# A change to a kernel

A Trainium2 kernel in Tile for eight cores. Each change is traced through the code before it is run; then its result is given, and at the end why.

## The inputs

From the reference program:

~~~python
kernel_name = 'mk_xattn_ffn_d1_seqx_r8_09ea27'
~~~

The reference program's inputs, by name, type and shape, before any split over the cores:

~~~text
x: bfloat16 [16, 64, 256]
ctx_2048: bfloat16 [16, 64, 256]
L0_xattn_w: bfloat16 [256]
L0_xattn_u: bfloat16 [256]
L0_ffn_gate_w: bfloat16 [256, 32]
L0_ffn_w_gate: bfloat16 [32, 256, 96]
L0_ffn_w_up: bfloat16 [32, 256, 96]
L0_ffn_w_down: bfloat16 [32, 96, 256]
~~~

## The kernel

This version passes the check below.

~~~python
import numpy as np
import concourse.bass as bass
from concourse import mybir
ALU = mybir.AluOpType
AF = mybir.ActivationFunctionType
F32 = mybir.dt.float32
BF16 = mybir.dt.bfloat16
GROUP = [list(range(8))]
def input_shard_spec():
    b = (("core_a", "core_b", "hbm"), None, None)
    return {"x": b, "ctx_2048": b}
def kernel(tc, ins, outs):
    nc = tc.nc
    out = outs[0]
    sel_np = np.zeros((8, 8), np.float32)
    for p in range(8):
        sel_np[p, :p] = 1.0
    sel_dram = nc.inline_tensor(np.repeat(sel_np[:, None, :], 128, axis=1).reshape(8 * 128, 8), name="selt")
    pid = nc.sync.partition_id()
    with tc.sbuf_pool(name="sb", bufs=1) as sb, tc.psum_pool(name="ps", bufs=1) as ps:
        def S(shape, dt, name):
            return sb.tile(shape, dt, name=name)
        x_sb = S([128, 256], BF16, "x_sb")
        ctx_sb = S([128, 256], BF16, "ctx_sb")
        w_sb = S([128, 2], BF16, "w_sb")
        u_sb = S([128, 2], BF16, "u_sb")
        gw = S([128, 2, 32], BF16, "gw")
        wg = S([128, 2, 32, 96], BF16, "wg")
        wu = S([128, 2, 32, 96], BF16, "wu")
        wd = S([128, 24, 256], BF16, "wd")
        sel = S([128, 8], F32, "sel")
        nc.sync.dma_start(out=x_sb[:], in_=ins["x"][:, :, :].rearrange("b t c -> (b t) c"))
        nc.scalar.dma_start(out=ctx_sb[:], in_=ins["ctx_2048"][:, :, :].rearrange("b t c -> (b t) c"))
        nc.gpsimd.dma_start(out=w_sb[:], in_=ins["L0_xattn_w"][:].rearrange("(j p) -> p j", j=2))
        nc.gpsimd.dma_start(out=u_sb[:], in_=ins["L0_xattn_u"][:].rearrange("(j p) -> p j", j=2))
        nc.gpsimd.dma_start(out=gw[:], in_=ins["L0_ffn_gate_w"][:, :].rearrange("(j p) e -> p j e", j=2))
        for src, dst in (("L0_ffn_w_gate", wg), ("L0_ffn_w_up", wu)):
            for j in range(2):
                eng = nc.sync if j == 0 else nc.scalar
                eng.dma_start(out=dst[:, j, :, :], in_=ins[src][:, 128 * j:128 * j + 128, :].rearrange("e p i -> p e i"))
        nc.sync.dma_start(
            out=wd[:],
            in_=ins["L0_ffn_w_down"][:, :, :].rearrange("e i h -> (e i) h").rearrange("(p j) h -> p j h", j=24),
        )
        nc.sync.dma_start(out=sel[:], in_=sel_dram[bass.ds(pid * 128, 128), :])
        idf = S([128, 128], F32, "idf")
        idb = S([128, 128], BF16, "idb")
        sut = S([128, 128], BF16, "sut")
        one = S([128, 128], BF16, "one")
        selo = S([128, 8, 128], BF16, "selo")
        eps = S([128, 1], F32, "eps")
        nc.vector.memset(eps[:], 1e-5)
        nc.gpsimd.memset(idf[:], 1.0)
        nc.gpsimd.affine_select(out=idf[:], in_=idf[:], compare_op=ALU.is_equal, fill=0.0, base=0,
                                pattern=[[-1, 128]], channel_multiplier=1)
        nc.vector.tensor_copy(idb[:], idf[:])
        nc.gpsimd.memset(one[:], 1.0)
        nc.gpsimd.affine_select(out=sut[:], in_=one[:], compare_op=ALU.is_gt, fill=0.0, base=0,
                                pattern=[[1, 128]], channel_multiplier=-1)
        nc.gpsimd.tensor_copy(selo[:], sel[:].unsqueeze(2).to_broadcast([128, 8, 128]))
        wf = S([128, 2], F32, "wf")
        uf = S([128, 2], F32, "uf")
        nc.vector.tensor_copy(wf[:], w_sb[:])
        nc.vector.tensor_copy(uf[:], u_sb[:])
        Wt, O, SS, PQ = [], [], [], []
        for j in range(2):
            t = S([128, 2, 64], F32, f"Wt{j}")
            nc.gpsimd.memset(t[:], 0.0)
            nc.vector.tensor_scalar(out=t[:], in0=t[:], scalar1=wf[:, j:j + 1], scalar2=None, op0=ALU.add)
            nc.vector.memset(t[:, :, 0:1], -1e38)
            Wt.append(t)
            O.append(S([128, 128], F32, f"O{j}"))
            t = S([128, 2, 2, 64], F32, f"SS{j}")
            nc.gpsimd.memset(t[:, :, :, 0:1], 80.0)
            SS.append(t)
            t = S([128, 2, 130], BF16, f"PQ{j}")
            nc.gpsimd.memset(t[:, :, 0:2], 0.0)
            PQ.append(t)
        def layernorm(src, dst, tag):
            st = S([128, 6], F32, "st" + tag)
            mv = S([128, 2], F32, "mv" + tag)
            ln = S([128, 1], F32, "ln" + tag)
            rstd = S([128, 1], F32, "rs" + tag)
            nc.vector.bn_stats(st[:], src)
            nc.vector.bn_aggr(mv[:], st[:])
            nc.scalar.activation(ln[:], mv[:, 1:2], AF.Ln, bias=eps[:], scale=1.0)
            nc.scalar.activation(rstd[:], ln[:], AF.Exp, bias=0.0, scale=-0.5)
            nc.vector.tensor_scalar(out=dst, in0=src, scalar1=mv[:, 0:1], scalar2=rstd[:],
                                    op0=ALU.subtract, op1=ALU.mult)
        vps = ps.tile([128, 2, 128], BF16, name="vps", tag="misc", bufs=2)
        vT = S([128, 2, 128], BF16, "vT")
        for j in range(2):
            nc.tensor.transpose(vps[:, j, :], ctx_sb[:, 128 * j:128 * j + 128], idb[:])
        nc.scalar.copy(vT[:], vps[:])
        kn = S([128, 256], F32, "kn")
        layernorm(x_sb[:], kn[:], "1")
        kps = ps.tile([128, 2, 128], F32, name="kps", tag="misc", bufs=2)
        for j in range(2):
            nc.tensor.transpose(kps[:, j, :], kn[:, 128 * j:128 * j + 128], idf[:])
        x2p = ps.tile([128, 256], F32, name="x2p", tag="x2")
        nc.tensor.matmul(x2p[:], lhsT=idb[:], rhs=x_sb[:], start=True, stop=False)
        for j in range(2):
            k = kps[:, j, :]
            nc.vector.tensor_tensor_scan(out=O[j][:], data0=Wt[j][:].rearrange("p b t -> p (b t)"), data1=k,
                                         initial=-1e38, op0=ALU.add, op1=ALU.max)
            kk = k.rearrange("p (b t) -> p b t", b=2)
            oo = O[j][:].rearrange("p (b t) -> p b t", b=2)
            for i, (sc, op) in enumerate(((wf, ALU.subtract), (uf, ALU.add))):
                nc.vector.scalar_tensor_tensor(out=SS[j][:, i, :, 1:64], in0=kk[:, :, 1:64], scalar=sc[:, j:j + 1],
                                               in1=oo[:, :, 0:63], op0=op, op1=ALU.subtract)
            s2 = SS[j][:].rearrange("p i b t -> p i (b t)")
            A = S([128, 2, 128], F32, f"A{j}")
            E = S([128, 2, 128], F32, f"E{j}")
            nc.scalar.activation(A[:], s2, AF.Exp, bias=0.0, scale=-1.0)
            nc.scalar.activation(E[:], s2, AF.Exp, bias=0.0, scale=1.0)
            A2 = S([128, 128], F32, f"A2{j}")
            V2 = S([128, 2, 128], F32, f"V2{j}")
            A1 = S([128, 128], BF16, f"A1{j}")
            V1 = S([128, 2, 128], BF16, f"V1{j}")
            nc.vector.tensor_scalar(out=A2[:], in0=A[:, 0, :], scalar1=1.0, scalar2=None, op0=ALU.min)
            nc.vector.tensor_scalar(out=V2[:, 1, :], in0=E[:, 0, :], scalar1=1.0, scalar2=None, op0=ALU.min)
            nc.vector.scalar_tensor_tensor(out=V2[:, 0, :], in0=E[:, 0, :], scalar=1.0, in1=vT[:, j, :],
                                           op0=ALU.min, op1=ALU.mult)
            nc.gpsimd.tensor_scalar(out=A1[:], in0=A[:, 1, :], scalar1=1.0, scalar2=None, op0=ALU.min)
            nc.gpsimd.tensor_scalar(out=V1[:, 1, :], in0=E[:, 1, :], scalar1=1.0, scalar2=None, op0=ALU.min)
            nc.gpsimd.tensor_tensor(out=V1[:, 0, :], in0=V1[:, 1, :], in1=vT[:, j, :], op=ALU.mult)
            for i in (1, 0):
                nc.vector.tensor_tensor_scan(out=PQ[j][:, i, 2:130], data0=A2[:], data1=V2[:, i, :],
                                             initial=0.0, op0=ALU.mult, op1=ALU.add)
            M = S([128, 2, 128], BF16, f"M{j}")
            N = S([128, 2, 128], BF16, f"N{j}")
            nc.vector.tensor_tensor(out=M[:], in0=A1[:].unsqueeze(1).to_broadcast([128, 2, 128]),
                                    in1=PQ[j][:, :, 1:129], op=ALU.mult)
            nc.vector.tensor_tensor(out=N[:], in0=M[:], in1=V1[:], op=ALU.add)
            L = S([128, 128], F32, f"L{j}")
            R = S([128, 128], BF16, f"R{j}")
            Y = S([128, 128], BF16, f"Y{j}")
            nc.scalar.activation(L[:], N[:, 1, :], AF.Ln, bias=0.0, scale=1.0)
            nc.scalar.activation(R[:], L[:], AF.Exp, bias=0.0, scale=-1.0)
            nc.vector.tensor_tensor(out=Y[:], in0=N[:, 0, :], in1=R[:], op=ALU.mult)
            nc.tensor.matmul(x2p[:, 128 * j:128 * j + 128], lhsT=Y[:], rhs=idb[:], start=False, stop=(j == 1))
        h = S([128, 256], BF16, "h")
        x2 = S([128, 256], F32, "x2")
        layernorm(x2p[:], h[:], "2")
        nc.scalar.copy(x2[:], x2p[:])
        hps = ps.tile([128, 2, 128], BF16, name="hps", tag="misc", bufs=2)
        hT = S([128, 2, 128], BF16, "hT")
        for j in range(2):
            nc.tensor.transpose(hps[:, j, :], h[:, 128 * j:128 * j + 128], idb[:])
        nc.vector.tensor_copy(hT[:], hps[:])
        lps = ps.tile([128, 32], F32, name="lps", tag="misc", bufs=2)
        for j in range(2):
            nc.tensor.matmul(lps[:], lhsT=hT[:, j, :], rhs=gw[:, j, :], start=(j == 0), stop=(j == 1))
        lg = S([128, 32], F32, "lg")
        nc.vector.tensor_copy(lg[:], lps[:])
        m8 = S([128, 8], F32, "m8")
        rep = S([128, 32], F32, "rep")
        mask = S([128, 32], BF16, "mask")
        every = S([128, 8, 32], BF16, "every")
        nc.vector.max(m8[:], lg[:])
        nc.vector.match_replace(rep[:], m8[:], lg[:], -3e38)
        nc.vector.tensor_tensor(out=mask[:], in0=rep[:], in1=lg[:], op=ALU.not_equal)
        with tc.collective(replica_groups=GROUP, shared_outs=[every[:]], sems=1) as cc:
            (recv,) = cc.sems
            inc = cc.remote_dma_broadcast_einops(every[:], mask[:], remote_sem=recv, repeat="R p f -> S p R f")
            cc.wait_inc(recv, inc, acquire=[every[:]])
        nm = S([128, 1], F32, "nm")
        ex = S([128, 32], F32, "ex")
        em = S([128, 32], F32, "em")
        sm = S([128, 1], F32, "sm")
        rs = S([128, 1], F32, "rs")
        nc.vector.tensor_scalar(out=nm[:], in0=m8[:, 0:1], scalar1=-1.0, scalar2=None, op0=ALU.mult)
        nc.scalar.activation(ex[:], lg[:], AF.Exp, bias=nm[:], scale=1.0)
        nc.vector.scalar_tensor_tensor(out=em[:], in0=ex[:], scalar=1.0, in1=mask[:], op0=ALU.mult, op1=ALU.mult,
                                       accum_out=sm[:])
        nc.vector.reciprocal(rs[:], sm[:])
        pps = ps.tile([128, 32], F32, name="pps", tag="misc", bufs=2)
        nc.tensor.matmul(pps[:], lhsT=sut[:], rhs=mask[:], start=True, stop=False)
        for r in range(8):
            nc.tensor.matmul(pps[:], lhsT=selo[:, r, :], rhs=every[:, r, :], start=False, stop=(r == 7))
        cw = S([128, 32, 4], BF16, "cw")
        nc.vector.scalar_tensor_tensor(out=cw[:], in0=pps[:].unsqueeze(2).to_broadcast([128, 32, 4]), scalar=512.0,
                                       in1=em[:].unsqueeze(2).to_broadcast([128, 32, 4]),
                                       op0=ALU.is_lt, op1=ALU.mult)
        cps = ps.tile([128, 128], F32, name="cps", tag="misc", bufs=2)
        nc.tensor.matmul(cps[:], lhsT=cw[:].rearrange("p e q -> p (e q)"), rhs=idb[:], start=True, stop=True)
        cB = S([128, 128], BF16, "cB")
        nc.vector.tensor_copy(cB[:], cps[:])
        ops = ps.tile([128, 256], F32, name="ops", tag="o")
        for g in range(6):
            gp = ps.tile([128, 4, 128], F32, name="gp", tag="g", bufs=2)
            up = ps.tile([128, 4, 128], F32, name="up", tag="u", bufs=2)
            for dst, wt in ((gp, wg), (up, wu)):
                for q in range(4):
                    jj = 4 * g + q
                    for k in range(2):
                        wap = wt[:, k, :, :].rearrange("p e i -> p (e i)")[:, jj::24]
                        nc.tensor.matmul(dst[:, q, :], lhsT=wap, rhs=hT[:, k, :], start=(k == 0), stop=(k == 1))
            sg = sb.tile([128, 4, 128], BF16, name="sg", bufs=3)
            a0 = sb.tile([128, 4, 128], BF16, name="a0", bufs=6)
            a = sb.tile([128, 4, 128], BF16, name="a", bufs=6)
            nc.scalar.activation(sg[:], gp[:], AF.Silu)
            nc.vector.tensor_tensor(out=a0[:], in0=sg[:], in1=up[:], op=ALU.mult)
            nc.vector.tensor_tensor(out=a[:], in0=a0[:], in1=cB[:].unsqueeze(1).to_broadcast([128, 4, 128]), op=ALU.mult)
            for q in range(4):
                jj = 4 * g + q
                nc.tensor.matmul(ops[:], lhsT=a[:, q, :], rhs=wd[:, jj, :], start=(jj == 0), stop=(jj == 23))
        res = S([128, 256], BF16, "res")
        nc.vector.scalar_tensor_tensor(out=res[:], in0=ops[:], scalar=rs[:], in1=x2[:], op0=ALU.mult, op1=ALU.add)
        allr = S([128, 8, 256], BF16, "allr")
        with tc.collective(replica_groups=GROUP, shared_outs=[allr[:]], sems=1) as cc:
            (recv,) = cc.sems
            inc = cc.remote_dma_broadcast_einops(allr[:], res[:], remote_sem=recv, repeat="R p f -> S p R f")
            cc.wait_inc(recv, inc, acquire=[allr[:]])
        nc.sync.dma_start(out=out[:, :, :].rearrange("(r b) t c -> (b t) r c", r=8), in_=allr[:])
~~~

## The check

Each version is built for the chip and then run in the instruction-level simulator with its race detector on. The run must end, and the outputs must be finite and agree with the reference within bounds. A version can fail by a data race, a semaphore race, a deadlock, NaN or inf, wrong values, a read of memory that it has not written, or a refusal by the build. The simulator fills memory that was never written with NaN and refuses most reads of bytes that still belong to an earlier tile. Tile gives a tile its slot at its first write; tiles of one tag take their slots in the order in which the code first writes them, while other ready work may be reordered; a deadlock over slots is found when the kernel is built.

## Change 1, to the kernel above

~~~diff
--- before.py
+++ after.py
@@ -3,12 +3,14 @@
 from concourse import mybir
 ALU = mybir.AluOpType
 AF = mybir.ActivationFunctionType
+ENG = mybir.EngineType
 F32 = mybir.dt.float32
 BF16 = mybir.dt.bfloat16
 GROUP = [list(range(8))]
 def input_shard_spec():
-    b = (("core_a", "core_b", "hbm"), None, None)
-    return {"x": b, "ctx_2048": b}
+    cores = ("core_a", "core_b", "hbm")
+    s = (cores, None, None)
+    return {"x": s, "ctx_2048": s, "L0_ffn_w_gate": s, "L0_ffn_w_up": s}
 def kernel(tc, ins, outs):
     nc = tc.nc
     out = outs[0]
@@ -16,200 +18,278 @@
     for p in range(8):
         sel_np[p, :p] = 1.0
     sel_dram = nc.inline_tensor(np.repeat(sel_np[:, None, :], 128, axis=1).reshape(8 * 128, 8), name="selt")
-    pid = nc.sync.partition_id()
     with tc.sbuf_pool(name="sb", bufs=1) as sb, tc.psum_pool(name="ps", bufs=1) as ps:
-        def S(shape, dt, name):
-            return sb.tile(shape, dt, name=name)
-        x_sb = S([128, 256], BF16, "x_sb")
-        ctx_sb = S([128, 256], BF16, "ctx_sb")
-        w_sb = S([128, 2], BF16, "w_sb")
-        u_sb = S([128, 2], BF16, "u_sb")
-        gw = S([128, 2, 32], BF16, "gw")
-        wg = S([128, 2, 32, 96], BF16, "wg")
-        wu = S([128, 2, 32, 96], BF16, "wu")
-        wd = S([128, 24, 256], BF16, "wd")
-        sel = S([128, 8], F32, "sel")
-        nc.sync.dma_start(out=x_sb[:], in_=ins["x"][:, :, :].rearrange("b t c -> (b t) c"))
-        nc.scalar.dma_start(out=ctx_sb[:], in_=ins["ctx_2048"][:, :, :].rearrange("b t c -> (b t) c"))
-        nc.gpsimd.dma_start(out=w_sb[:], in_=ins["L0_xattn_w"][:].rearrange("(j p) -> p j", j=2))
-        nc.gpsimd.dma_start(out=u_sb[:], in_=ins["L0_xattn_u"][:].rearrange("(j p) -> p j", j=2))
-        nc.gpsimd.dma_start(out=gw[:], in_=ins["L0_ffn_gate_w"][:, :].rearrange("(j p) e -> p j e", j=2))
-        for src, dst in (("L0_ffn_w_gate", wg), ("L0_ffn_w_up", wu)):
-            for j in range(2):
-                eng = nc.sync if j == 0 else nc.scalar
-                eng.dma_start(out=dst[:, j, :, :], in_=ins[src][:, 128 * j:128 * j + 128, :].rearrange("e p i -> p e i"))
-        nc.sync.dma_start(
-            out=wd[:],
-            in_=ins["L0_ffn_w_down"][:, :, :].rearrange("e i h -> (e i) h").rearrange("(p j) h -> p j h", j=24),
-        )
-        nc.sync.dma_start(out=sel[:], in_=sel_dram[bass.ds(pid * 128, 128), :])
-        idf = S([128, 128], F32, "idf")
-        idb = S([128, 128], BF16, "idb")
-        sut = S([128, 128], BF16, "sut")
-        one = S([128, 128], BF16, "one")
-        selo = S([128, 8, 128], BF16, "selo")
-        eps = S([128, 1], F32, "eps")
-        nc.vector.memset(eps[:], 1e-5)
-        nc.gpsimd.memset(idf[:], 1.0)
-        nc.gpsimd.affine_select(out=idf[:], in_=idf[:], compare_op=ALU.is_equal, fill=0.0, base=0,
-                                pattern=[[-1, 128]], channel_multiplier=1)
-        nc.vector.tensor_copy(idb[:], idf[:])
-        nc.gpsimd.memset(one[:], 1.0)
-        nc.gpsimd.affine_select(out=sut[:], in_=one[:], compare_op=ALU.is_gt, fill=0.0, base=0,
-                                pattern=[[1, 128]], channel_multiplier=-1)
-        nc.gpsimd.tensor_copy(selo[:], sel[:].unsqueeze(2).to_broadcast([128, 8, 128]))
-        wf = S([128, 2], F32, "wf")
-        uf = S([128, 2], F32, "uf")
-        nc.vector.tensor_copy(wf[:], w_sb[:])
-        nc.vector.tensor_copy(uf[:], u_sb[:])
-        Wt, O, SS, PQ = [], [], [], []
-        for j in range(2):
-            t = S([128, 2, 64], F32, f"Wt{j}")
-            nc.gpsimd.memset(t[:], 0.0)
-            nc.vector.tensor_scalar(out=t[:], in0=t[:], scalar1=wf[:, j:j + 1], scalar2=None, op0=ALU.add)
-            nc.vector.memset(t[:, :, 0:1], -1e38)
-            Wt.append(t)
-            O.append(S([128, 128], F32, f"O{j}"))
-            t = S([128, 2, 2, 64], F32, f"SS{j}")
-            nc.gpsimd.memset(t[:, :, :, 0:1], 80.0)
-            SS.append(t)
-            t = S([128, 2, 130], BF16, f"PQ{j}")
-            nc.gpsimd.memset(t[:, :, 0:2], 0.0)
-            PQ.append(t)
-        def layernorm(src, dst, tag):
-            st = S([128, 6], F32, "st" + tag)
-            mv = S([128, 2], F32, "mv" + tag)
-            ln = S([128, 1], F32, "ln" + tag)
-            rstd = S([128, 1], F32, "rs" + tag)
-            nc.vector.bn_stats(st[:], src)
-            nc.vector.bn_aggr(mv[:], st[:])
-            nc.scalar.activation(ln[:], mv[:, 1:2], AF.Ln, bias=eps[:], scale=1.0)
-            nc.scalar.activation(rstd[:], ln[:], AF.Exp, bias=0.0, scale=-0.5)
-            nc.vector.tensor_scalar(out=dst, in0=src, scalar1=mv[:, 0:1], scalar2=rstd[:],
-                                    op0=ALU.subtract, op1=ALU.mult)
-        vps = ps.tile([128, 2, 128], BF16, name="vps", tag="misc", bufs=2)
-        vT = S([128, 2, 128], BF16, "vT")
-        for j in range(2):
-            nc.tensor.transpose(vps[:, j, :], ctx_sb[:, 128 * j:128 * j + 128], idb[:])
-        nc.scalar.copy(vT[:], vps[:])
-        kn = S([128, 256], F32, "kn")
-        layernorm(x_sb[:], kn[:], "1")
-        kps = ps.tile([128, 2, 128], F32, name="kps", tag="misc", bufs=2)
-        for j in range(2):
-            nc.tensor.transpose(kps[:, j, :], kn[:, 128 * j:128 * j + 128], idf[:])
-        x2p = ps.tile([128, 256], F32, name="x2p", tag="x2")
-        nc.tensor.matmul(x2p[:], lhsT=idb[:], rhs=x_sb[:], start=True, stop=False)
-        for j in range(2):
-            k = kps[:, j, :]
-            nc.vector.tensor_tensor_scan(out=O[j][:], data0=Wt[j][:].rearrange("p b t -> p (b t)"), data1=k,
-                                         initial=-1e38, op0=ALU.add, op1=ALU.max)
-            kk = k.rearrange("p (b t) -> p b t", b=2)
-            oo = O[j][:].rearrange("p (b t) -> p b t", b=2)
-            for i, (sc, op) in enumerate(((wf, ALU.subtract), (uf, ALU.add))):
-                nc.vector.scalar_tensor_tensor(out=SS[j][:, i, :, 1:64], in0=kk[:, :, 1:64], scalar=sc[:, j:j + 1],
-                                               in1=oo[:, :, 0:63], op0=op, op1=ALU.subtract)
-            s2 = SS[j][:].rearrange("p i b t -> p i (b t)")
-            A = S([128, 2, 128], F32, f"A{j}")
-            E = S([128, 2, 128], F32, f"E{j}")
-            nc.scalar.activation(A[:], s2, AF.Exp, bias=0.0, scale=-1.0)
-            nc.scalar.activation(E[:], s2, AF.Exp, bias=0.0, scale=1.0)
-            A2 = S([128, 128], F32, f"A2{j}")
-            V2 = S([128, 2, 128], F32, f"V2{j}")
-            A1 = S([128, 128], BF16, f"A1{j}")
-            V1 = S([128, 2, 128], BF16, f"V1{j}")
-            nc.vector.tensor_scalar(out=A2[:], in0=A[:, 0, :], scalar1=1.0, scalar2=None, op0=ALU.min)
-            nc.vector.tensor_scalar(out=V2[:, 1, :], in0=E[:, 0, :], scalar1=1.0, scalar2=None, op0=ALU.min)
-            nc.vector.scalar_tensor_tensor(out=V2[:, 0, :], in0=E[:, 0, :], scalar=1.0, in1=vT[:, j, :],
-                                           op0=ALU.min, op1=ALU.mult)
-            nc.gpsimd.tensor_scalar(out=A1[:], in0=A[:, 1, :], scalar1=1.0, scalar2=None, op0=ALU.min)
-            nc.gpsimd.tensor_scalar(out=V1[:, 1, :], in0=E[:, 1, :], scalar1=1.0, scalar2=None, op0=ALU.min)
-            nc.gpsimd.tensor_tensor(out=V1[:, 0, :], in0=V1[:, 1, :], in1=vT[:, j, :], op=ALU.mult)
-            for i in (1, 0):
-                nc.vector.tensor_tensor_scan(out=PQ[j][:, i, 2:130], data0=A2[:], data1=V2[:, i, :],
-                                             initial=0.0, op0=ALU.mult, op1=ALU.add)
-            M = S([128, 2, 128], BF16, f"M{j}")
-            N = S([128, 2, 128], BF16, f"N{j}")
-            nc.vector.tensor_tensor(out=M[:], in0=A1[:].unsqueeze(1).to_broadcast([128, 2, 128]),
-                                    in1=PQ[j][:, :, 1:129], op=ALU.mult)
-            nc.vector.tensor_tensor(out=N[:], in0=M[:], in1=V1[:], op=ALU.add)
-            L = S([128, 128], F32, f"L{j}")
-            R = S([128, 128], BF16, f"R{j}")
-            Y = S([128, 128], BF16, f"Y{j}")
-            nc.scalar.activation(L[:], N[:, 1, :], AF.Ln, bias=0.0, scale=1.0)
-            nc.scalar.activation(R[:], L[:], AF.Exp, bias=0.0, scale=-1.0)
-            nc.vector.tensor_tensor(out=Y[:], in0=N[:, 0, :], in1=R[:], op=ALU.mult)
-            nc.tensor.matmul(x2p[:, 128 * j:128 * j + 128], lhsT=Y[:], rhs=idb[:], start=False, stop=(j == 1))
-        h = S([128, 256], BF16, "h")
-        x2 = S([128, 256], F32, "x2")
-        layernorm(x2p[:], h[:], "2")
-        nc.scalar.copy(x2[:], x2p[:])
-        hps = ps.tile([128, 2, 128], BF16, name="hps", tag="misc", bufs=2)
-        hT = S([128, 2, 128], BF16, "hT")
-        for j in range(2):
-            nc.tensor.transpose(hps[:, j, :], h[:, 128 * j:128 * j + 128], idb[:])
-        nc.vector.tensor_copy(hT[:], hps[:])
-        lps = ps.tile([128, 32], F32, name="lps", tag="misc", bufs=2)
-        for j in range(2):
-            nc.tensor.matmul(lps[:], lhsT=hT[:, j, :], rhs=gw[:, j, :], start=(j == 0), stop=(j == 1))
-        lg = S([128, 32], F32, "lg")
-        nc.vector.tensor_copy(lg[:], lps[:])
-        m8 = S([128, 8], F32, "m8")
-        rep = S([128, 32], F32, "rep")
-        mask = S([128, 32], BF16, "mask")
-        every = S([128, 8, 32], BF16, "every")
-        nc.vector.max(m8[:], lg[:])
-        nc.vector.match_replace(rep[:], m8[:], lg[:], -3e38)
-        nc.vector.tensor_tensor(out=mask[:], in0=rep[:], in1=lg[:], op=ALU.not_equal)
-        with tc.collective(replica_groups=GROUP, shared_outs=[every[:]], sems=1) as cc:
-            (recv,) = cc.sems
-            inc = cc.remote_dma_broadcast_einops(every[:], mask[:], remote_sem=recv, repeat="R p f -> S p R f")
-            cc.wait_inc(recv, inc, acquire=[every[:]])
-        nm = S([128, 1], F32, "nm")
-        ex = S([128, 32], F32, "ex")
-        em = S([128, 32], F32, "em")
-        sm = S([128, 1], F32, "sm")
-        rs = S([128, 1], F32, "rs")
-        nc.vector.tensor_scalar(out=nm[:], in0=m8[:, 0:1], scalar1=-1.0, scalar2=None, op0=ALU.mult)
-        nc.scalar.activation(ex[:], lg[:], AF.Exp, bias=nm[:], scale=1.0)
-        nc.vector.scalar_tensor_tensor(out=em[:], in0=ex[:], scalar=1.0, in1=mask[:], op0=ALU.mult, op1=ALU.mult,
-                                       accum_out=sm[:])
-        nc.vector.reciprocal(rs[:], sm[:])
-        pps = ps.tile([128, 32], F32, name="pps", tag="misc", bufs=2)
-        nc.tensor.matmul(pps[:], lhsT=sut[:], rhs=mask[:], start=True, stop=False)
-        for r in range(8):
-            nc.tensor.matmul(pps[:], lhsT=selo[:, r, :], rhs=every[:, r, :], start=False, stop=(r == 7))
-        cw = S([128, 32, 4], BF16, "cw")
-        nc.vector.scalar_tensor_tensor(out=cw[:], in0=pps[:].unsqueeze(2).to_broadcast([128, 32, 4]), scalar=512.0,
-                                       in1=em[:].unsqueeze(2).to_broadcast([128, 32, 4]),
-                                       op0=ALU.is_lt, op1=ALU.mult)
-        cps = ps.tile([128, 128], F32, name="cps", tag="misc", bufs=2)
-        nc.tensor.matmul(cps[:], lhsT=cw[:].rearrange("p e q -> p (e q)"), rhs=idb[:], start=True, stop=True)
-        cB = S([128, 128], BF16, "cB")
-        nc.vector.tensor_copy(cB[:], cps[:])
-        ops = ps.tile([128, 256], F32, name="ops", tag="o")
-        for g in range(6):
-            gp = ps.tile([128, 4, 128], F32, name="gp", tag="g", bufs=2)
-            up = ps.tile([128, 4, 128], F32, name="up", tag="u", bufs=2)
-            for dst, wt in ((gp, wg), (up, wu)):
-                for q in range(4):
-                    jj = 4 * g + q
-                    for k in range(2):
-                        wap = wt[:, k, :, :].rearrange("p e i -> p (e i)")[:, jj::24]
-                        nc.tensor.matmul(dst[:, q, :], lhsT=wap, rhs=hT[:, k, :], start=(k == 0), stop=(k == 1))
-            sg = sb.tile([128, 4, 128], BF16, name="sg", bufs=3)
-            a0 = sb.tile([128, 4, 128], BF16, name="a0", bufs=6)
-            a = sb.tile([128, 4, 128], BF16, name="a", bufs=6)
-            nc.scalar.activation(sg[:], gp[:], AF.Silu)
-            nc.vector.tensor_tensor(out=a0[:], in0=sg[:], in1=up[:], op=ALU.mult)
-            nc.vector.tensor_tensor(out=a[:], in0=a0[:], in1=cB[:].unsqueeze(1).to_broadcast([128, 4, 128]), op=ALU.mult)
+        wh = [sb.tile([128, 4, 8, 192], BF16, name=f"wh{i}") for i in range(2)]
+        every = sb.tile([128, 8, 32], BF16, name="every")
+        allr = sb.tile([128, 8, 256], BF16, name="allr")
+        with tc.manual_schedule(engines={ENG.PE, ENG.Activation, ENG.DVE, ENG.Pool, ENG.SP}):
+            with tc.collective(replica_groups=GROUP, shared_outs=[wh[0][:], wh[1][:], every[:], allr[:]],
+                               sems=4) as cc:
+                body(tc, nc, ins, out, sel_dram, sb, ps, cc, wh, every, allr)
+def body(tc, nc, ins, out, sel_dram, sb, ps, cc, wh, every, allr):
+    def S(shape, dt, name):
+        return sb.tile(shape, dt, name=name)
+    def P(shape, dt, name, tag="misc", bufs=2):
+        return ps.tile(shape, dt, name=name, tag=tag, bufs=bufs)
+    V, A_, G, T, SP = nc.vector, nc.scalar, nc.gpsimd, nc.tensor, nc.sync
+    x_sb = S([128, 256], BF16, "x_sb")
+    ctx_sb = S([128, 256], BF16, "ctx_sb")
+    w_sb = S([128, 2], BF16, "w_sb")
+    u_sb = S([128, 2], BF16, "u_sb")
+    gw = S([128, 2, 32], BF16, "gw")
+    ws = [S([128, 2, 2, 4, 48], BF16, f"ws{i}") for i in range(2)]
+    wd = [S([128, 12, 256], BF16, f"wd{i}") for i in range(2)]
+    sel = S([128, 8], F32, "sel")
+    def load_shard(eng, src, gu, h):
+        for k in range(2):
+            eng.dma_start(out=ws[h][:, gu, k, :, :],
+                          in_=ins[src][:, 128 * k:128 * k + 128, 48 * h:48 * h + 48].rearrange("e p i -> p e i"))
+    def load_down(eng, h):
+        for q in range(4):
+            i0 = 48 * h + 12 * q
+            eng.dma_start(out=wd[h][q::4, :, :], in_=ins["L0_ffn_w_down"][:, i0:i0 + 12, :])
+    A_.dma_start(out=ctx_sb[:], in_=ins["ctx_2048"][:, :, :].rearrange("b t c -> (b t) c"))
+    SP.dma_start(out=x_sb[:], in_=ins["x"][:, :, :].rearrange("b t c -> (b t) c"))
+    load_shard(SP, "L0_ffn_w_gate", 0, 0)
+    load_shard(A_, "L0_ffn_w_up", 1, 0)
+    SP.dma_start(out=w_sb[:], in_=ins["L0_xattn_w"][:].rearrange("(j p) -> p j", j=2))
+    SP.dma_start(out=u_sb[:], in_=ins["L0_xattn_u"][:].rearrange("(j p) -> p j", j=2))
+    load_shard(SP, "L0_ffn_w_gate", 0, 1)
+    load_shard(SP, "L0_ffn_w_up", 1, 1)
+    SP.dma_start(out=gw[:], in_=ins["L0_ffn_gate_w"][:, :].rearrange("(j p) e -> p j e", j=2))
+    pid = SP.partition_id()
+    SP.dma_start(out=sel[:], in_=sel_dram[bass.ds(pid * 128, 128), :])
+    A_.preload_act_table_set("natural_log_exp_and_others")
+    z = S([128, 256], BF16, "z")
+    idf = S([128, 128], F32, "idf")
+    idb = S([128, 128], BF16, "idb")
+    sut = S([128, 128], BF16, "sut")
+    one = S([128, 128], BF16, "one")
+    selo = S([128, 8, 128], BF16, "selo")
+    eps = S([128, 1], F32, "eps")
+    V.memset(z[:], 0.0)
+    V.memset(eps[:], 1e-5)
+    G.memset(idf[:], 1.0)
+    G.affine_select(out=idf[:], in_=idf[:], compare_op=ALU.is_equal, fill=0.0, base=0,
+                    pattern=[[-1, 128]], channel_multiplier=1)
+    V.tensor_copy(idb[:], idf[:])
+    Wt, O, SS, PQ = [], [], [], []
+    for j in range(2):
+        Wt.append(S([128, 2, 64], F32, f"Wt{j}"))
+        O.append(S([128, 128], F32, f"O{j}"))
+        t = S([128, 2, 64], F32, f"SS{j}")
+        G.memset(t[:, :, 0:1], 1e30)
+        SS.append(t)
+        t = S([128, 2, 130], BF16, f"PQ{j}")
+        G.memset(t[:, :, 0:2], 0.0)
+        PQ.append(t)
+    G.memset(one[:], 1.0)
+    G.affine_select(out=sut[:], in_=one[:], compare_op=ALU.is_gt, fill=0.0, base=0,
+                    pattern=[[1, 128]], channel_multiplier=-1)
+    for j in range(2):
+        G.tensor_copy(Wt[j][:], w_sb[:, j:j + 1].unsqueeze(2).to_broadcast([128, 2, 64]))
+        G.memset(Wt[j][:, :, 0:1], -1e38)
+    uw = S([128, 2], F32, "uw")
+    nuw = S([128, 2], F32, "nuw")
+    G.tensor_tensor(out=uw[:], in0=u_sb[:], in1=w_sb[:], op=ALU.add)
+    G.tensor_scalar(out=nuw[:], in0=uw[:], scalar1=-1.0, scalar2=None, op0=ALU.mult)
+    incs = [None] * 2
+    sems = cc.sems
+    for h in range(2):
+        incs[h] = cc.remote_dma_broadcast_einops(
+            wh[h][:], ws[h][:].rearrange("p g k e i -> p (g k) (e i)"), remote_sem=sems[h],
+            repeat="R p a f -> S p a R f")
+        cc.wait_inc(sems[h], incs[h], acquire=[wh[h][:]])
+    ops = P([128, 256], F32, "ops", tag="o", bufs=1)
+    def warm(n):
+        for _ in range(n):
+            T.matmul(ops[:], lhsT=z[:, 0:128], rhs=z[:], start=True, stop=True)
+    class LN:
+        def __init__(self, src, tag):
+            self.src, self.tag = src, tag
+            self.st = S([128, 6], F32, "st" + tag)
+            self.mv = S([128, 2], F32, "mv" + tag)
+            self.ln = S([128, 1], F32, "ln" + tag)
+            self.rstd = S([128, 1], F32, "rs" + tag)
+        def stats(self):
+            V.bn_stats(self.st[:], self.src)
+            V.bn_aggr(self.mv[:], self.st[:])
+            A_.activation(self.ln[:], self.mv[:, 1:2], AF.Ln, bias=eps[:], scale=1.0)
+            A_.activation(self.rstd[:], self.ln[:], AF.Exp, bias=0.0, scale=-0.5)
+        def norm(self, dst, src):
+            V.tensor_scalar(out=dst, in0=src, scalar1=self.mv[:, 0:1], scalar2=self.rstd[:],
+                            op0=ALU.subtract, op1=ALU.mult)
+    cols = [slice(0, 128), slice(128, 256)]
+    ln1 = LN(x_sb[:], "1")
+    ln1.stats()
+    vps = P([128, 2, 128], BF16, "vps")
+    vT = S([128, 2, 128], BF16, "vT")
+    for j in range(2):
+        T.transpose(vps[:, j, :], ctx_sb[:, cols[j]], idb[:])
+    A_.copy(vT[:], vps[:])
+    kn = S([128, 256], F32, "kn")
+    ln1.norm(kn[:], x_sb[:])
+    kps = P([128, 2, 128], F32, "kps")
+    for j in range(2):
+        T.transpose(kps[:, j, :], kn[:, cols[j]], idf[:])
+    x2p = P([128, 256], F32, "x2p", tag="x2", bufs=1)
+    T.matmul(x2p[:], lhsT=idb[:], rhs=x_sb[:], start=True, stop=False)
+    def btv(ap):
+        return ap.rearrange("p (b t) -> p b t", b=2)
+    B = [S([128, 2, 128], F32, f"B{j}") for j in range(2)]
+    D = [S([128, 2, 128], F32, f"D{j}") for j in range(2)]
+    C = [S([128, 4, 128], BF16, f"C{j}") for j in range(2)]
+    V1 = [S([128, 128], BF16, f"V1{j}") for j in range(2)]
+    V2 = [S([128, 128], BF16, f"V2{j}") for j in range(2)]
+    M = [S([128, 2, 128], BF16, f"M{j}") for j in range(2)]
+    N = [S([128, 2, 128], BF16, f"N{j}") for j in range(2)]
+    L = [S([128, 128], F32, f"L{j}") for j in range(2)]
+    R = [S([128, 128], BF16, f"R{j}") for j in range(2)]
+    Y = [S([128, 128], BF16, f"Y{j}") for j in range(2)]
+    def scan_o(j):
+        V.tensor_tensor_scan(out=O[j][:], data0=Wt[j][:].rearrange("p b t -> p (b t)"), data1=kps[:, j, :],
+                             initial=-1e38, op0=ALU.add, op1=ALU.max)
+    def gap(j):
+        V.scalar_tensor_tensor(out=SS[j][:, :, 1:64], in0=btv(kps[:, j, :])[:, :, 1:64], scalar=w_sb[:, j:j + 1],
+                               in1=btv(O[j][:])[:, :, 0:63], op0=ALU.subtract, op1=ALU.subtract)
+    def args_w(j):
+        s = SS[j][:].rearrange("p b t -> p (b t)")
+        V.tensor_scalar(out=B[j][:, 0, :], in0=s, scalar1=-1.0, scalar2=0.0, op0=ALU.mult, op1=ALU.min)
+        V.tensor_scalar(out=B[j][:, 1, :], in0=s, scalar1=0.0, scalar2=None, op0=ALU.min)
+    def args_u(j, i):
+        s = SS[j][:].rearrange("p b t -> p (b t)")
+        sc, bias = ((1.0, uw), (-1.0, nuw))[i]
+        A_.activation(D[j][:, i, :], s, AF.Relu, bias=bias[:, j:j + 1], scale=sc)
+    def exp_w(j):
+        A_.activation(C[j][:, 0:2, :], B[j][:], AF.Exp, bias=0.0, scale=1.0)
+        G.tensor_tensor(out=V2[j][:], in0=C[j][:, 1, :], in1=vT[:, j, :], op=ALU.mult)
+    def exp_u(j):
+        A_.activation(C[j][:, 2:4, :], D[j][:], AF.Exp, bias=0.0, scale=-1.0)
+        G.tensor_tensor(out=V1[j][:], in0=C[j][:, 3, :], in1=vT[:, j, :], op=ALU.mult)
+    def scan_q(j):
+        V.tensor_tensor_scan(out=PQ[j][:, 1, 2:130], data0=C[j][:, 0, :], data1=C[j][:, 1, :],
+                             initial=0.0, op0=ALU.mult, op1=ALU.add)
+    def scan_p(j):
+        V.tensor_tensor_scan(out=PQ[j][:, 0, 2:130], data0=C[j][:, 0, :], data1=V2[j][:],
+                             initial=0.0, op0=ALU.mult, op1=ALU.add)
+    def mix(j):
+        V.tensor_tensor(out=M[j][:], in0=C[j][:, 2, :].unsqueeze(1).to_broadcast([128, 2, 128]),
+                        in1=PQ[j][:, :, 1:129], op=ALU.mult)
+        V.tensor_tensor(out=N[j][:, 1, :], in0=M[j][:, 1, :], in1=C[j][:, 3, :], op=ALU.add)
+        V.tensor_tensor(out=N[j][:, 0, :], in0=M[j][:, 0, :], in1=V1[j][:], op=ALU.add)
+        A_.activation(L[j][:], N[j][:, 1, :], AF.Ln, bias=0.0, scale=1.0)
+        A_.activation(R[j][:], L[j][:], AF.Exp, bias=0.0, scale=-1.0)
+    def fin(j):
+        V.tensor_tensor(out=Y[j][:], in0=N[j][:, 0, :], in1=R[j][:], op=ALU.mult)
+        T.matmul(x2p[:, cols[j]], lhsT=Y[j][:], rhs=idb[:], start=False, stop=(j == 1))
+    scan_o(0)
+    gap(0)
+    args_w(0)
+    args_u(0, 0)
+    exp_w(0)
+    scan_o(1)
+    gap(1)
+    args_w(1)
+    args_u(0, 1)
+    exp_w(1)
+    exp_u(0)
+    args_u(1, 0)
+    args_u(1, 1)
+    exp_u(1)
+    scan_q(0)
+    scan_p(0)
+    scan_q(1)
+    scan_p(1)
+    mix(0)
+    mix(1)
+    warm(14)
+    fin(0)
+    fin(1)
+    h = S([128, 256], BF16, "h")
+    x2 = S([128, 256], F32, "x2")
+    ln2 = LN(x2p[:], "2")
+    ln2.stats()
+    ln2.norm(h[:], x2p[:])
+    A_.copy(x2[:], x2p[:])
+    hps = P([128, 2, 128], BF16, "hps")
+    hT = S([128, 2, 128], BF16, "hT")
+    warm(6)
+    for j in range(2):
+        T.transpose(hps[:, j, :], h[:, cols[j]], idb[:])
+    V.tensor_copy(hT[:], hps[:])
+    lps = P([128, 32], F32, "lps")
+    for j in range(2):
+        T.matmul(lps[:], lhsT=hT[:, j, :], rhs=gw[:, j, :], start=(j == 0), stop=(j == 1))
+    m8 = S([128, 8], F32, "m8")
+    rep = S([128, 32], F32, "rep")
+    mask = S([128, 32], BF16, "mask")
+    nm = S([128, 1], F32, "nm")
+    ex = S([128, 32], F32, "ex")
+    em = S([128, 32], F32, "em")
+    sm = S([128, 1], F32, "sm")
+    rs = S([128, 1], F32, "rs")
+    V.max(m8[:], lps[:])
+    V.tensor_scalar(out=nm[:], in0=m8[:, 0:1], scalar1=-1.0, scalar2=None, op0=ALU.mult)
+    A_.activation(ex[:], lps[:], AF.Exp, bias=nm[:], scale=1.0)
+    V.match_replace(rep[:], m8[:], lps[:], -3e38)
+    V.tensor_tensor(out=mask[:], in0=rep[:], in1=lps[:], op=ALU.not_equal)
+    inc = cc.remote_dma_broadcast_einops(every[:], mask[:], remote_sem=sems[2], repeat="R p f -> S p R f")
+    cc.wait_inc(sems[2], inc, acquire=[every[:]])
+    G.tensor_copy(selo[:], sel[:].unsqueeze(2).to_broadcast([128, 8, 128]))
+    for i in range(2):
+        load_down(SP, i)
+    V.scalar_tensor_tensor(out=em[:], in0=ex[:], scalar=1.0, in1=mask[:], op0=ALU.mult, op1=ALU.mult,
+                           accum_out=sm[:])
+    V.reciprocal(rs[:], sm[:])
+    acts = []
+    def gate_up(g):
+        gp = P([128, 4, 128], F32, "gp", tag="g")
+        up = P([128, 4, 128], F32, "up", tag="u")
+        for gu, dst in ((0, gp), (1, up)):
             for q in range(4):
-                jj = 4 * g + q
-                nc.tensor.matmul(ops[:], lhsT=a[:, q, :], rhs=wd[:, jj, :], start=(jj == 0), stop=(jj == 23))
-        res = S([128, 256], BF16, "res")
-        nc.vector.scalar_tensor_tensor(out=res[:], in0=ops[:], scalar=rs[:], in1=x2[:], op0=ALU.mult, op1=ALU.add)
-        allr = S([128, 8, 256], BF16, "allr")
-        with tc.collective(replica_groups=GROUP, shared_outs=[allr[:]], sems=1) as cc:
-            (recv,) = cc.sems
-            inc = cc.remote_dma_broadcast_einops(allr[:], res[:], remote_sem=recv, repeat="R p f -> S p R f")
-            cc.wait_inc(recv, inc, acquire=[allr[:]])
-        nc.sync.dma_start(out=out[:, :, :].rearrange("(r b) t c -> (b t) r c", r=8), in_=allr[:])
+                hh, jj = divmod(4 * g + q, 12)
+                for k in range(2):
+                    wap = wh[hh][:, 2 * gu + k, :, :].rearrange("p r f -> p (r f)")[:, jj::12]
+                    T.matmul(dst[:, q, :], lhsT=wap, rhs=hT[:, k, :], start=(k == 0), stop=(k == 1))
+        sg = sb.tile([128, 4, 128], BF16, name="sg", bufs=3)
+        a0 = sb.tile([128, 4, 128], BF16, name="a0", bufs=6)
+        A_.activation(sg[:], gp[:], AF.Silu)
+        V.tensor_tensor(out=a0[:], in0=sg[:], in1=up[:], op=ALU.mult)
+        acts.append(a0)
+    a_s = {}
+    def scale(g):
+        a = sb.tile([128, 4, 128], BF16, name="a", bufs=6)
+        V.tensor_tensor(out=a[:], in0=acts[g][:], in1=cB[:].unsqueeze(1).to_broadcast([128, 4, 128]), op=ALU.mult)
+        a_s[g] = a
+    def down(g):
+        for q in range(4):
+            jj = 4 * g + q
+            hh, r = divmod(jj, 12)
+            T.matmul(ops[:], lhsT=a_s[g][:, q, :], rhs=wd[hh][:, r, :], start=(jj == 0), stop=(jj == 23))
+    for g in range(3):
+        gate_up(g)
+    pps = P([128, 32], F32, "pps")
+    T.matmul(pps[:], lhsT=sut[:], rhs=mask[:], start=True, stop=False)
+    for r in range(8):
+        T.matmul(pps[:], lhsT=selo[:, r, :], rhs=every[:, r, :], start=False, stop=(r == 7))
+    cw = S([128, 32, 4], BF16, "cw")
+    V.scalar_tensor_tensor(out=cw[:], in0=pps[:].unsqueeze(2).to_broadcast([128, 32, 4]), scalar=512.0,
+                           in1=em[:].unsqueeze(2).to_broadcast([128, 32, 4]), op0=ALU.is_lt, op1=ALU.mult)
+    cps = P([128, 128], F32, "cps")
+    T.matmul(cps[:], lhsT=cw[:].rearrange("p e q -> p (e q)"), rhs=idb[:], start=True, stop=True)
+    cB = S([128, 128], BF16, "cB")
+    V.tensor_copy(cB[:], cps[:])
+    gate_up(3)
+    scale(0)
+    gate_up(4)
+    scale(1)
+    gate_up(5)
+    for g in range(2, 6):
+        scale(g)
+    for g in range(6):
+        down(g)
+    res = S([128, 256], BF16, "res")
+    V.scalar_tensor_tensor(out=res[:], in0=ops[:], scalar=rs[:], in1=x2[:], op0=ALU.mult, op1=ALU.add)
+    inc = cc.remote_dma_broadcast_einops(allr[:], res[:], remote_sem=sems[3], repeat="R p f -> S p R f")
+    cc.wait_inc(sems[3], inc, acquire=[allr[:]])
+    SP.dma_start(out=out[:, :, :].rearrange("(r b) t c -> (b t) r c", r=8), in_=allr[:])
~~~

### Trace

1. The diff, hunk by hunk.
 - Header: an `ENG` alias. `L0_ffn_w_gate` and `L0_ffn_w_up` are now sharded on dim 0, 32/8 = 4 experts per core.
 - Kernel frame: `wh[0..1]`, `every` and `allr` sit in one collective with `sems=4`, inside `tc.manual_schedule` over five engines.
 - Loads: `ws[h]` shards and `wd[h]` halves replace `wg`, `wu`, `wd`.
 - Constants: `z` is new, `Wt` is a broadcast copy, `SS` has one plane filled with 1e30, and `uw`, `nuw` are new.
 - Weight gather: two broadcasts on `sems[0]`, `sems[1]`.
 - Attention: `B`, `D`, `C` in place of `A`, `E`, `A1`, `A2`; the j chains are interleaved; `warm` matmuls go into `ops`.
 - Router: reads `lps` directly; `sems[2]`.
 - FFN: indices over `wh`, `wd`; all `down` calls come last; `sems[3]`.

2. Weight index. `ws[h]` is [128, 2, 2, 4, 48]. The source rearrange "p (g k) (e i)" gives [128, 4, 192], and the gather puts core R at `wh[h][:, a, R, :]`. The flattened run is 8*192 = 1536, and the flat index is 48*E + i with E = 4R + e. The slice `[:, jj::12]` has 128 entries. Entry p is 12p + jj, so E = p // 4 and i = 12*(p % 4) + jj. p = 0: expert 0, i = jj. p = 5: 60 + jj, expert 1, i = 12 + jj. p = 127: 1524 + jj, expert 31, i = 36 + jj. The plane is `2 * gu + k`, which is the (g k) order.

3. Does `wd` use the same rows? `wd[h][q::4, :, :]` takes expert e at partition 4e + q, rows from `48 * h + 12 * q`. At p = 5 that is e = 1, q = 1, row 48h + 12 + r. This equals step 2. `divmod(4 * g + q, 12)` gives half 0 for g = 0..2 and half 1 for g = 3..5, in both `gate_up` and `down`. Four DMAs of 32 partitions cover all 128. The partition step is on the leading dim, the place where the Trainium skill's DMA page says the DGE takes partitions. `cw` as "(e q)" also yields 4e + q, so the routing weight matches.

4. Attention algebra. Now SS = k - w - O, and the former second plane is SS + (u + w), which is `uw`. `B` holds min(-s, 0) and min(s, 0), so `C[:, 0]`, `C[:, 1]` are min(exp(-s), 1) and min(exp(s), 1). `D[:, 0]` = relu(s + uw); its exp with scale -1 is min(exp(-s_u), 1). `D[:, 1]` = relu(-s - uw) gives min(exp(s_u), 1). All four former factors return.

5. Does 1e30 make inf or NaN? At t = 0 the arguments are -1e30 and 0, then relu values 1e30 and 0. The exps are 0, 1, 0, 1. No product of 0 and inf appears. The `O` scan starts at -1e38 + -1e38 = -2e38, within fp32; the second batch's first step also gets -1e38 and resets to k. The Ln argument at t = 0 is 1; later one of `C[:, 2]`, `C[:, 3]` is 1 and the previous Q is close to 1 or more, so it stays positive.

6. Precision: the decay `C[:, 0]` is now bf16 where `A2` was fp32, and a scan multiplies it over up to 64 steps. Is that a fault? The same rounded decay acts in numerator and denominator, so each weight moves by roughly a percent at worst and the normalised mean by less. The result is added to a residual that carries `x`. A near tie in the top 8 could flip, but the previous version also had bf16 `A1`, `N` and `h`. It remains a small risk.

7. Written before read. `SS` column 0 comes from `G.memset` and 1:64 from `gap`. `C` planes 0:2 come from `exp_w`, 2:4 from `exp_u`, before `scan_q` and `mix`. `PQ` columns 1:129 are memset column 1 plus scan output. `Wt` is a full copy, then column 0. `z` is memset before `warm`. `selo` is copied from the loaded `sel` before the `pps` matmuls. `cB` is assigned before the first `scale(0)` call, so the closure resolves. Rebinding `h` to a tile comes after the loops that use it as an index.

8. Operand legality. `w_sb[:, j:j + 1]` is a bf16 pointer scalar beside fp32 data; the Trainium skill's VectorE page lets a [P, 1] scalar keep its own dtype. `uw`, `nuw` are fp32 biases. `gap` has one PSUM input (`kps`) and one SBUF (`O`). `mask` has `rep` in SBUF and `lps` in PSUM. `match_replace` takes only `lps` from PSUM. Pool reads `C`, `vT`, `w_sb`, `u_sb`, `sel`, all SBUF. Nothing is refused here.

9. PSUM. Tags are misc 2, x2 1, o 1, g 2, u 2, which is 8 banks, full but not over. Misc order is vps, kps, hps, lps, pps, cps. `hps` reuses `vps` after `vT`; `lps` reuses `kps` after `gap(1)`; `pps` reuses `hps` after `hT`; `cps` reuses `lps` after `mask`. Each last reader precedes in program order. `ops` is rewritten by `warm` with `start=True`, and `down` at jj = 0 starts again, so the warm values vanish. `x2p` keeps one start over the bank and two accumulating writes.

10. Can `A_.activation(ex[:], lps[:]...)` collide with `V.match_replace` on the `lps` bank? Both read one bank and only tile tracking separates them. Tile orders any same-bank pair of engines within a tensor. Whether `manual_schedule` keeps that tracking is not printed, but the code has no hand-made waits for its many ordinary RAW edges either, so it plainly depends on automatic semaphores.

11. Deadlock under written order. Every consumer follows its producer in the text, so in-order engines make no RAW cycle. Pool may stall at `cc.wait_inc(sems[0], ...)`, but all `ws` loads on SP and ACT are issued before it and depend on nothing later. Send h = 1 may follow wait h = 0 on every core alike, so no core holds another's send. `gp`, `up` with two slots: `gate_up(2)` needs Silu(0) and `a0`(0), both earlier. `acts` use a0 6 of 6; `a` 6 of 6; sg cycles 3 after `a0`. `down` trailing therefore holds no slot anyone waits for.

12. Semaphores. Four distinct sems, one broadcast and one wait each; no increment can meet another's wait. `wh[h]`, `every` and `allr` are each written once and acquired before PE or SP reads them. The collective's entry handshake is not printed.

13. SBUF: `wh` is 2 * 12288 bytes per partition, the same as `wg` plus `wu`; `ws` adds 2 * 1536. Growth is small.

14. Weighing. No certain fault was found. What remains is the bf16 decay and the unprinted behaviour of the scheduling and collective scopes. The riskiest new access is PE reading `wh[hh]`, closed by `cc.wait_inc(sems[h], incs[h], acquire=[wh[h][:]])`. The forecast is a pass.

Verdict before the run: it passes the check (chance of passing: 77 in 100).

### Result

The version passed the check.

## Why change 1 passed

A near version produced NaN or inf:

~~~text
concourse.bass_interp.WorkerFailure: Worker process crashed during simulation: 2 (exit code 1), 3 (exit code 1), 4 (exit code 1), 5 (exit code 1), 6 (exit code 1), 8 (exit code 1)
Worker 2 raised bass_rust.NonfiniteError: dt.float32@SS0_150_set:[[128, 128], [1, 128]]_acted has 256 nonfinite elements, 1.5625%
(The other workers' errors are in this exception's `raised`, and on stderr.)
~~~

From that version to this one (the hunks that bear on the fault; 3 others are left out):

~~~diff
--- before.py
+++ after.py
@@ -151,17 +153,18 @@
         V.scalar_tensor_tensor(out=SS[j][:, :, 1:64], in0=btv(kps[:, j, :])[:, :, 1:64], scalar=w_sb[:, j:j + 1],
                                in1=btv(O[j][:])[:, :, 0:63], op0=ALU.subtract, op1=ALU.subtract)
-    def exps(j, first):
+    def args_w(j):
         s = SS[j][:].rearrange("p b t -> p (b t)")
-        if first:
-            A_.activation(X[j][:, 0, :], s, AF.Exp, bias=0.0, scale=-1.0)
-            A_.activation(X[j][:, 1, :], s, AF.Exp, bias=0.0, scale=1.0)
-        else:
-            A_.activation(X[j][:, 2, :], s, AF.Exp, bias=nuw[:, j:j + 1], scale=-1.0)
-            A_.activation(X[j][:, 3, :], s, AF.Exp, bias=uw[:, j:j + 1], scale=1.0)
-    def clamp(j, first):
-        r = slice(0, 2) if first else slice(2, 4)
-        V.tensor_scalar(out=C[j][:, r, :], in0=X[j][:, r, :], scalar1=1.0, scalar2=None, op0=ALU.min)
-        dst, e = (V2, 1) if first else (V1, 3)
-        G.tensor_tensor(out=dst[j][:], in0=C[j][:, e, :], in1=vT[:, j, :], op=ALU.mult)
+        V.tensor_scalar(out=B[j][:, 0, :], in0=s, scalar1=-1.0, scalar2=0.0, op0=ALU.mult, op1=ALU.min)
+        V.tensor_scalar(out=B[j][:, 1, :], in0=s, scalar1=0.0, scalar2=None, op0=ALU.min)
+    def args_u(j, i):
+        s = SS[j][:].rearrange("p b t -> p (b t)")
+        sc, bias = ((1.0, uw), (-1.0, nuw))[i]
+        A_.activation(D[j][:, i, :], s, AF.Relu, bias=bias[:, j:j + 1], scale=sc)
+    def exp_w(j):
+        A_.activation(C[j][:, 0:2, :], B[j][:], AF.Exp, bias=0.0, scale=1.0)
+        G.tensor_tensor(out=V2[j][:], in0=C[j][:, 1, :], in1=vT[:, j, :], op=ALU.mult)
+    def exp_u(j):
+        A_.activation(C[j][:, 2:4, :], D[j][:], AF.Exp, bias=0.0, scale=-1.0)
+        G.tensor_tensor(out=V1[j][:], in0=C[j][:, 3, :], in1=vT[:, j, :], op=ALU.mult)
     def scan_q(j):
         V.tensor_tensor_scan(out=PQ[j][:, 1, 2:130], data0=C[j][:, 0, :], data1=C[j][:, 1, :],
~~~

The easiest place to break was the sentinel `G.memset(t[:, :, 0:1], 1e30)`, which writes column 0 of each batch in `SS`. The passing code bounds the argument before Exp. `args_w` forms min(-s, 0) and min(s, 0); `args_u` applies Relu to s + uw and -s - uw, and `exp_u` uses `scale=-1.0`. Every Exp argument in `exp_w` and `exp_u` is therefore at most 0, and the sentinel gives 0, 1, 0, 1.

The near version ran `A_.activation(X[j][:, 1, :], s, AF.Exp, bias=0.0, scale=1.0)` on raw `s` and applied `ALU.min` only afterwards, in `clamp`. Exp of 1e30 overflows. The message names `SS0` with 256 nonfinite elements: 128 partitions times 2 sentinel columns, 1.5625% of 128 * 128. The name does not say which plane; likely the `scale=1.0` one of `exps(0, True)`, since its `scale=-1.0` neighbour gives 0.

The kernel before the change also clamped after Exp, but its sentinel was 80.0, whose exponential fits fp32. The rule comes from the message: the simulator rejects a nonfinite activation result when it is made, so a later min cannot rescue it.

On a chip. No chip run of this version is shown, and a pass in the simulator leaves that open.

The trace in hindsight. The forecast was right. Step 5 decided it, computing the four exponentials at the sentinel.

Step 1, "one plane filled with 1e30": only column 0 of each batch is filled. Step 6, "roughly a percent at worst": bf16 rounding is up to 2^-8, about 0.4%, per factor, and up to 62 rounded factors reach a value that `mix` uses, so aligned errors could reach about a quarter. Step 11, "Pool may stall at `cc.wait_inc(sems[0], ...)`": by default that call executes nothing and holds no engine; later accesses to the acquired buffers wait.

Step 10's tracking under `manual_schedule` and step 12's handshake rested on unprinted lines. The pass settles, for the checker, the doubts over bf16 decay, scheduling and collective scope.

To carry over. When a change enlarges a sentinel that feeds Exp in both signs, evaluate each Exp at the sentinel and check that the clamp acts on its argument, not on its result.
